# A change to a kernel

A Trainium2 kernel in Tile. Each change is traced through the code before it is run; then its result is given, and at the end why.

## The inputs

From the reference program:

~~~python
kernel_name = 'mk_adaln_d2_jaxref_r8_9d8ab7'
~~~

The reference program's inputs, by name, type and shape:

~~~text
L0_attn_x: float32 [8, 512, 128]
L0_attn_ln1_w: float32 [128]
L0_attn_ln1_b: float32 [128]
L0_attn_ln2_w: float32 [128]
L0_attn_ln2_b: float32 [128]
L0_attn_q_w: float32 [128, 128]
L0_attn_q_b: float32 [128]
L0_attn_k_w: float32 [128, 128]
L0_attn_k_b: float32 [128]
L0_attn_v_w: float32 [128, 128]
L0_attn_v_b: float32 [128]
L0_attn_o_w: float32 [128, 128]
L0_attn_o_b: float32 [128]
L0_attn_in_proj_w: float32 [128, 512]
L0_attn_conv_w: float32 [256, 4]
L0_attn_conv_b: float32 [256]
L0_attn_x_proj_w: float32 [256, 40]
L0_attn_dt_w: float32 [8, 256]
L0_attn_dt_b: float32 [256]
L0_attn_A_log: float32 [256, 16]
L0_attn_D_param: float32 [256]
L0_attn_ssm_out_w: float32 [256, 128]
L0_attn_mix_weight: float32 [128]
L0_attn_ffn_w1: float32 [128, 512]
L0_attn_ffn_b1: float32 [512]
L0_attn_ffn_w2: float32 [512, 128]
L0_attn_ffn_b2: float32 [128]
L0_ffn_Wr1: float32 [128, 32]
L0_ffn_br1: float32 [32]
L0_ffn_Wr2: float32 [32, 8]
L0_ffn_br2: float32 [8]
L0_ffn_Ws1: float32 [128, 512]
L0_ffn_bs1: float32 [512]
L0_ffn_Ws2: float32 [512, 128]
L0_ffn_bs2: float32 [128]
L0_ffn_We1: float32 [8, 128, 512]
L0_ffn_be1: float32 [8, 512]
L0_ffn_We2: float32 [8, 512, 128]
L0_ffn_be2: float32 [8, 128]
L0_c: float32 [8, 128]
L0_wmod: float32 [128, 768]
L1_attn_Wq: float32 [128, 128]
L1_attn_bq: float32 [128]
L1_attn_Wk: float32 [128, 128]
L1_attn_bk: float32 [128]
L1_attn_Wv: float32 [128, 128]
L1_attn_bv: float32 [128]
L1_ffn_W_r: float32 [128, 128]
L1_ffn_W_k: float32 [128, 128]
L1_ffn_W_v: float32 [128, 128]
L1_ffn_mu_r: float32 [128]
L1_ffn_mu_k: float32 [128]
L1_c: float32 [8, 128]
L1_wmod: float32 [128, 768]
~~~

## The kernel

This version passes the check below. Parts that the changes do not touch are left out, as marked.

~~~python
from contextlib import ExitStack
from itertools import chain
import concourse.bass as bass
import concourse.tile as tile
from concourse import mybir
from concourse._compat import with_exitstack
F32 = mybir.dt.float32
BF16 = mybir.dt.bfloat16
U32 = mybir.dt.uint32
AF = mybir.ActivationFunctionType
ALU = mybir.AluOpType
AX = mybir.AxisListType
PSUM = bass.MemoryType.PSUM
DRAM = bass.MemoryType.DRAM
P = 128
NB = 8
T = 512
NTT = T // P
C = 128
NH, HD = 16, 8
NG = NH // 4
HV = HD + 1
DI, DS, DC, DR = 256, 16, 4, 8
NDI = DI // P
NE = 8
# ... lines 26 to 28 left out
PADS = 65 - NB
NEG = -1.0e30
EPS = 1e-5
MIX, REST, SECOND = range(3)
_VEC = [
    ("ln1_w", 1), ("ln1_b", 1), ("ln2_w", 1), ("ln2_b", 1), ("q_b", NG), ("k_b", NG),
    ("o_b", 1), ("conv_w", NDI * DC), ("conv_b", NDI), ("dt_b", NDI), ("A_log", NDI * DS),
    ("D", NDI), ("mix", 1), ("ffn_b1", NFF), ("ffn_b2", 1), ("br1", 1),
    ("b1", (NE + 1) * NFF), ("b2", NE + 1), ("mu_r", 1), ("mu_k", 1),
]
_WA = [
    ("q", NG * P), ("k", NG * P), ("v", NH * HV), ("o", NG * C), ("in", 2 * DI),
    ("xp", NDI * 80), ("so", NDI * C), ("f1", FF), ("f2", NFF * C), ("r1", 32),
]
# ... lines 43 to 49 stand in the diff
    at, out = 0, {}
    for name, n in spec:
        out[name] = (at, at + n)
        at += n
    return out, at
VEC, NVEC = _cols(_VEC)
# ... lines 56 to 59 left out
MSK, NMSK = _cols(_MASK)
# ... lines 61 to 78 left out
):
    nc = tc.nc
    const = ctx.enter_context(tc.tile_pool(name="const", bufs=1))
    pmm = ctx.enter_context(tc.tile_pool(name="pmm", bufs=3, space=PSUM))
    dram = ctx.enter_context(tc.tile_pool(name="dram", bufs=2, space=DRAM))
    io = ctx.enter_context(tc.tile_pool(name="io", bufs=1))
    lnp = ctx.enter_context(tc.tile_pool(name="lnp", bufs=1))
# ... lines 86 to 93 left out
    wr2_sb = const.tile([32, NE], F32, name="wr2_sb")
# ... lines 95 to 97 left out
    def cv(name, j=0, n=1):
        a, _ = VEC[name]
        return vec_sb[:, a + j : a + j + n]
    def cw(name):
        a, b = WA[name]
        return wa_sb[:, a:b]
    def cc(name):
        a, b = CST[name]
        return cst_sb[:, a:b]
    def crow(name):
        a, b = ROW[name]
# ... lines 109 to 114 stand in the diff
    nc.vector.tensor_copy(ident_b, ident)
    masks_b = const.tile([P, NMSK], BF16, name="masks_b")
    mask_b, maskT_b = (masks_b[:, a:b] for a, b in (MSK["mask"], MSK["maskT"]))
    own = const.tile([P, 10 + NG + NDI * DS + NB], F32, name="own")
    qb_s = own[:, 10 : 10 + NG]
    A_sb = own[:, 10 + NG : 10 + NG + NDI * DS].rearrange("p (c n) -> p c n", c=NDI)
    alpha, beta, ob_a = (own[:, k : k + 1] for k in range(1, 4))
    omu = own[:, 4:6]
    mhalf = own[:, 6:10]
    nc.gpsimd.memset(mhalf, -0.5)
    xT = const.tile([P, NB, T], F32, name="xT")
    def mm_tile(name):
        return pmm.tile([P, 512], F32, tag="mm", name=name)
    mods = []
    with tc.tile_pool(name="modp", bufs=1) as modp:
# ... lines 130 to 132 left out
        for l in range(2):
            wm = modp.tile([P, 6, C], F32, name=f"wm{l}")
            nc.sync.dma_start(out=wm, in_=wmod[l].rearrange("p (j c) -> p j c", j=6))
            ct = modp.tile([P, NB], F32, name=f"ct{l}")
# ... lines 137 to 158 left out
    def mod(l, j, b):
        return mods[l][:, j, b : b + 1]
# ... lines 161 to 171 left out
    def weave(*parts):
        live = []
        for k, (pieces, whole, begin, end) in enumerate(parts):
            live.append([begin, k, iter(pieces), (end - begin) / whole])
        while live:
            part = min(live)
            cost = next(part[2], None)
            if cost is None:
                live.remove(part)
            else:
                part[0] += cost * part[3]
    marks = []
    def mark(ins):
        marks[:] = [ins.ins]
    def paced(pieces):
        pieces, cost = iter(pieces), 0.0
        while cost is not None:
            if marks:
                with tc.issue_after(marks[0]):
                    cost = next(pieces, None)
            else:
                cost = next(pieces, None)
            if cost is not None:
                yield cost
# ... lines 196 to 213 stand in the diff
        for j, (_, lo) in enumerate(blocks):
# ... lines 215 to 221 stand in the diff
        sd = lnp.tile([P, NTT], F32, tag=f"ln_r{lane}", name=f"{name}_r")
# ... lines 223 to 229 stand in the diff
                rps[:, k : lo + P],
                lhsT=sd[:, j : j + 1].to_broadcast([P, P]),
                rhs=ident[:, k - lo :],
                start=True,
                stop=True,
            )
# ... lines 236 to 243 stand in the diff
    NQ = NB // 2
    wb_sb = const.tile([P, NWB], F32, name="wb_sb")
    at2 = []
    def cwb(name):
        lo, hi = WB[name]
        return wb_sb[:, lo:hi]
    def half(k):
        return slice(U * k, U * k + U)
    def attention2(s, at):
        hT = at.tile([P, 2, T], F32, tag="pr", name=f"hT{s}", bufs=2)[:, 0, :]
        yield from layernorm(hT, xT[:, s, :], mod(1, 1, s), mod(1, 0, s), f"lnc{s}", SECOND)
        kv = at.tile([P, NB, 2, C], F32, tag="kv", name=f"kv{s}", bufs=1)
        q = at.tile([P, NQ, C], F32, tag="q2", name=f"q2_{s}", bufs=1)
        bias = crow("qkv_b").unsqueeze(1)
        for i0 in range(0, NB, 2):
            ps = mm_tile(f"kv{s}_{i0}")
            for i in range(2):
                for k in range(2):
                    nc.tensor.matmul(
                        ps[half(k), 2 * C * i : 2 * C * (i + 1)],
                        lhsT=hT[:, (i0 + i) * U : (i0 + i + 1) * U],
                        rhs=cwb("qkv")[:, C:],
                        start=True,
                        stop=True,
                    )
            nc.vector.tensor_add(
                kv[:, i0 : i0 + 2, :, :].rearrange("p i k c -> p i (k c)"),
                ps.rearrange("p (i c) -> p i c", i=2),
                bias[:, :, C:].to_broadcast([P, 2, 2 * C]),
            )
            yield 0.9
        ps = mm_tile(f"q2{s}")
        for i in range(NQ):
            for k in range(2):
                nc.tensor.matmul(
                    ps[half(k), C * i : C * (i + 1)],
                    lhsT=hT[:, (NQ * k + i) * U : (NQ * k + i + 1) * U],
                    rhs=cwb("qkv")[:, :C],
                    start=True,
                    stop=True,
                )
        nc.vector.tensor_add(
            q, ps.rearrange("p (i c) -> p i c", i=NQ), bias[:, :, :C].to_broadcast([P, NQ, C])
        )
        yield 0.9
        yield from paced(attended(s, at, q, kv))
    def attended(s, at, q, kv):
        sc = at.tile([P, NQ, NB, H1], F32, tag="sc", name=f"sc{s}", bufs=1)
        def summed(last):
            i, pr = last
# ... lines 294 to 300 left out
        for i in range(NQ):
            pr = at.tile([P, NB, C], F32, tag="pr", name=f"pr{s}_{i}", bufs=2)
# ... lines 303 to 310 left out
        scale = float(D1) ** -0.5
# ... lines 312 to 317 left out
        nc.scalar.activation(sc, sc, AF.Exp, scale=scale)
        nc.scalar.activation(mx, mx, AF.Exp, scale=-scale)
        sm = at.tile([P, NQ, H1], F32, tag="sm", name=f"sm{s}", bufs=1)
        nc.vector.tensor_reduce(sm, sc.rearrange("p i j h -> p i h j"), AX.X, ALU.add)
        nc.vector.scalar_tensor_tensor(
            sm, mx, float(PADS), sm, op0=ALU.mult, op1=ALU.add
# ... lines 324 to 326 left out
        ao = at.tile([P, NQ, C], F32, tag="ao", name=f"ao1_{s}", bufs=1)
        def gathered(last):
            i, pr = last
            nc.vector.tensor_reduce(ao[:, i, :], pr.rearrange("p j c -> p c j"), AX.X, ALU.add)
        last = None
        for i in range(NQ):
            pr = at.tile([P, NB, C], F32, tag="pr", name=f"pv{s}_{i}", bufs=2)
            s4 = [P, NB, H1, D1]
            nc.gpsimd.tensor_mul(
                pr.rearrange("p j (h d) -> p j h d", d=D1),
                kv[:, :, 1, :].rearrange("p j (h d) -> p j h d", d=D1),
                sc[:, i, :, :].unsqueeze(3).to_broadcast(s4),
            )
            if last:
                gathered(last)
# ... lines 342 to 347 stand in the diff
                out=kept[NQ * k : NQ * (k + 1)].rearrange("i u c -> u i c"), in_=ao[half(k)]
            )
        at2.append(kept)
    def load_x(b):
        xin = io.tile([P, NTT, C], F32, tag="xio", name=f"xin{b}")
        nc.sync.dma_start(out=xin, in_=x[b].rearrange("(j p) c -> p j c", p=P))
        ps = mm_tile(f"xT{b}")
        for j in range(NTT):
            nc.tensor.transpose(ps[:, j * P : (j + 1) * P], xin[:, j, :], ident)
        nc.scalar.copy(xT[:, b, :], ps)
    with ExitStack() as l0:
# ... lines 359 to 362 left out
        ssm = l0.enter_context(tc.tile_pool(name="ssm", bufs=2))
        wk = l0.enter_context(tc.tile_pool(name="wk", bufs=2))
        a2 = l0.enter_context(tc.tile_pool(name="a2", bufs=2))
        mpad = const.tile([P, NTT, 4, 32], F32, name="mpad")
        nc.gpsimd.memset(mpad, 0.0)
        def quadrant(i):
            return slice(32 * i, 32 * i + 32)
        def attention(b):
            h, xn = ready[b]
            va = act.tile([P, NTT, NH * HV + 32 - HV], F32, tag="va", name=f"va{b}", bufs=2)
            nc.gpsimd.memset(va[:, :, NH * HV :], 0.0)
            for j0 in range(0, NTT, 2):
                ps = mm_tile(f"v{b}_{j0}")
                for j in range(2):
                    nc.tensor.matmul(
                        ps[:, j * NH * HV : (j + 1) * NH * HV],
                        lhsT=xn[:, (j0 + j) * P : (j0 + j + 1) * P],
                        rhs=cw("v"),
# ... lines 381 to 383 left out
                nc.vector.tensor_add(
                    va[:, j0 : j0 + 2, : NH * HV],
                    ps[:, : 2 * NH * HV].rearrange("p (j c) -> p j c", j=2),
                    crow("v_b").unsqueeze(1).to_broadcast([P, 2, NH * HV]),
                )
                yield 0.6
            qTs, kTs, sums, avs = {}, {}, {}, {}
            def projections(g):
                ps = mm_tile(f"q{b}_{g}")
                nc.tensor.matmul(
                    ps, lhsT=cw("q")[:, g * P : (g + 1) * P], rhs=xn, start=True, stop=True
                )
                qT = act.tile([P, T], F32, tag="qT", name=f"qT{b}_{g}", bufs=2)
                nc.scalar.activation(qT, ps, AF.Identity, bias=qb_s[:, g : g + 1], scale=qscale)
                yield 0.9
                ps = mm_tile(f"k{b}_{g}")
                nc.tensor.matmul(
# ... lines 401 to 447 stand in the diff
                    nc.tensor.transpose(
                        ps[:, qi * P : (qi + 1) * P],
                        mpad[:, qi, :, :].rearrange("p i d -> p (i d)"),
                        ident,
                    )
                mark(nc.vector.tensor_add(qTs[g], qTs[g], ps))
# ... lines 454 to 486 stand in the diff
                a = sums.pop(g)
                dps = mm_tile(f"den{b}_{g}")
                for j in range(NTT):
                    nc.tensor.matmul(
                        dps[:, 4 * j : 4 * j + 4],
# ... lines 492 to 496 left out
                rd = wk.tile([P, NTT * 4], F32, tag="rd", name=f"rd{b}_{g}")
                nc.vector.reciprocal(rd, dps[:, : NTT * 4])
                yield 0.9
                rps = mm_tile(f"rb{b}_{g}")
                for j in range(NTT):
                    for i in range(4):
                        nc.tensor.matmul(
                            rps[quadrant(i), j * P : (j + 1) * P],
                            lhsT=rd[:, 4 * j + i : 4 * j + i + 1].to_broadcast([P, 32]),
                            rhs=ident,
                            start=True,
                            stop=True,
# ... lines 509 to 544 stand in the diff
            for c in range(NDI):
                ps = mm_tile(f"xs{b}_{c}")
                nc.tensor.matmul(
                    ps, lhsT=cw("in")[:, c * P : (c + 1) * P], rhs=xn, start=True, stop=True
                )
                t = act.tile([P, T], F32, tag=f"xc{c}", name=f"xc{b}_{c}")
                nc.vector.tensor_scalar(
                    t, ps, cv("conv_w", c * DC + DC - 1), cv("conv_b", c), ALU.mult, ALU.add
                )
                for j in range(1, DC):
                    nc.vector.scalar_tensor_tensor(
                        t[:, j:],
                        ps[:, : T - j],
                        cv("conv_w", c * DC + DC - 1 - j),
                        t[:, j:],
                        op0=ALU.mult,
                        op1=ALU.add,
                    )
                xc.append(t)
                yield 0.9
            for c in range(NDI):
                ps = mm_tile(f"z{b}_{c}")
# ... lines 567 to 580 left out
            for c in range(NDI):
                nc.tensor.matmul(
                    ps[:80, :],
                    lhsT=cw("xp")[:, c * 80 : (c + 1) * 80],
                    rhs=xc[c],
# ... lines 586 to 588 left out
            xd = wk.tile([80, T], F32, tag="xd", name=f"xd_sb{b}", bufs=1)
            nc.scalar.copy(xd, ps[:80, :])
# ... lines 591 to 595 left out
            for c in range(NDI):
                ps = mm_tile(f"dt{b}_{c}")
# ... lines 598 to 600 left out
                    rhs=xd[0:DR, :],
                    start=True,
                    stop=True,
                )
                e = wk.tile([P, T], F32, tag="th", name=f"dte{b}_{c}")
# ... lines 606 to 612 stand in the diff
                nc.vector.scalar_tensor_tensor(e, w, -1.0, e, op0=ALU.add, op1=ALU.subtract)
                nc.gpsimd.tensor_sub(u, u, e)
                dt.append(u)
                dtx.append(w)
                yield 0.9
            yield 0.9
            for c in range(NDI):
                nc.scalar.activation(dtx[c], dtx[c], AF.Ln)
                nc.gpsimd.tensor_add(dt[c], dt[c], dtx[c])
                nc.gpsimd.tensor_mul(dtx[c], dt[c], xc[c])
            inputs[b] = xc, zs, bc, dt, dtx
        def ssm_scan(b, h, xc, zs, bc, dt, dtx):
            NN = 2
            units = [(n0, c) for n0 in range(0, DS, NN) for c in range(NDI)]
            das, bcs, summed = {}, {}, []
            def decays(n0, c):
                da = ssm.tile([P, NN, T], F32, tag="da", name=f"da{b}_{n0}_{c}", bufs=4)
                for n in range(NN):
                    nc.scalar.activation(
                        da[:, n, :], dt[c], AF.Exp, scale=A_sb[:, c, n0 + n : n0 + n + 1]
                    )
                das[n0, c] = da
            def add(n0, c, hs):
# ... lines 636 to 645 left out
            for u, (n0, c) in enumerate(units):
                if c == 0:
                    bcs = [
                        ssm.tile([P, NN, T], F32, tag=f"bc{k}", name=f"bc{b}_{n0}_{k}")
# ... lines 650 to 657 left out
                da = das.pop((n0, c))
# ... lines 659 to 676 left out
            for c in range(NDI):
                nc.gpsimd.tensor_mul(xc[c], xc[c], zs[c])
                yield 0.5
            yield 0.5
            ps = mm_tile(f"so{b}")
            for c in range(NDI):
                nc.tensor.matmul(
                    ps,
                    lhsT=cw("so")[:, c * C : (c + 1) * C],
                    rhs=xc[c],
# ... lines 687 to 689 left out
            nc.vector.scalar_tensor_tensor(h, ps, beta, h, op0=ALU.mult, op1=ALU.add)
            yield 1.0
        def head(b):
            load_x(b)
            yield 0.5
            h = act.tile([P, T], F32, tag="h", name=f"h{b}", bufs=3)
            yield from layernorm(h, xT[:, b, :], mod(0, 1, b), mod(0, 0, b), f"lna{b}", MIX)
            xn = act.tile([P, T], F32, tag="xn", name=f"xn{b}", bufs=2)
            yield from layernorm(xn, h, cv("ln1_w"), cv("ln1_b"), f"ln1{b}", MIX)
# ... lines 699 to 705 stand in the diff
                nc.tensor.matmul(
                    ps, lhsT=cw("f1")[:, m * P : (m + 1) * P], rhs=h2, start=True, stop=True
                )
                t = wk.tile([P, T], F32, tag="hid", name=f"hid{b}_{m}", bufs=4)
                nc.scalar.activation(t, ps, AF.Gelu, bias=cv("ffn_b1", m))
                hid.append(t)
            yield 3.4
            ps = mm_tile(f"f2{b}")
            for m in range(NFF):
                nc.tensor.matmul(
                    ps,
                    lhsT=cw("f2")[:, m * C : (m + 1) * C],
                    rhs=hid[m],
                    start=(m == 0),
                    stop=(m == NFF - 1),
                )
            nc.vector.scalar_tensor_tensor(h, ps, cv("ffn_b2"), h, op0=ALU.add, op1=ALU.add)
            nc.vector.scalar_tensor_tensor(
                xT[:, b, :], h, mod(0, 2, b), xT[:, b, :], op0=ALU.mult, op1=ALU.add
# ... lines 725 to 731 stand in the diff
            nc.tensor.matmul(ps[:32, :], lhsT=cw("r1"), rhs=hm, start=True, stop=True)
            r1 = wk.tile([32, T], F32, tag="tr", name=f"r1_sb{b}", bufs=1)
            nc.scalar.activation(r1, ps[:32, :], AF.Relu, bias=cv("br1")[:32])
            yield 0.9
            ps = mm_tile(f"lg{b}")
            for j in range(NTT):
                nc.tensor.matmul(
                    ps[:, j * NE : (j + 1) * NE],
# ... lines 740 to 744 left out
            sh = [P, NTT, NE]
            def wide(t):
                return t.unsqueeze(2).to_broadcast(sh)
            def over(t):
                return t.unsqueeze(1).to_broadcast(sh)
            lg = wk.tile(sh, F32, tag="lg", name=f"lg_sb{b}", bufs=1)
            nc.vector.tensor_add(
                lg, ps[:, : NTT * NE].rearrange("p (j e) -> p j e", j=NTT), over(crow("br2"))
            )
            st = wk.tile([P, 6, NTT], F32, tag="rst", name=f"rst{b}")
# ... lines 755 to 793 left out
        def experts(b, hm, we):
            acc = wk.tile([P, T], F32, tag="moe", name=f"moe{b}", bufs=1)
            wd = None
            for e in range(NE + 1):
                we1 = wk.tile([P, FF], F32, tag="we1", name=f"we1{b}_{e}")
                nc.sync.dma_start(out=we1, in_=w1[:, e, :])
                we2 = wk.tile([P, NFF, C], F32, tag="we2", name=f"we2{b}_{e}")
# ... lines 801 to 826 left out
                if e:
                    nc.vector.scalar_tensor_tensor(
                        wb, ps, cv("b2", e), wb, op0=ALU.add, op1=ALU.mult
                    )
                    nc.gpsimd.tensor_add(acc, acc, wb)
                else:
                    nc.vector.tensor_scalar(acc, ps, cv("b2", 0), None, ALU.add)
                yield 3.4
            nc.vector.scalar_tensor_tensor(
                xT[:, b, :], acc, mod(0, 5, b), xT[:, b, :], op0=ALU.mult, op1=ALU.add
            )
        ready, inputs, routed = {}, {}, {}
        nc.sync.dma_start(out=wb_sb, in_=wb)
        def finish(b, h):
            yield from tail(b, h)
            yield from experts(b, *routed.pop(b))
        def some(pieces, n):
            for _ in range(n):
                cost = next(pieces, None)
                if cost is None:
                    break
# ... lines 848 to 862 stand in the diff
                    parts.append((attention2(b - 2, a2), 23.4, 0.0, 1.0))
# ... lines 864 to 872 stand in the diff
            pl1 = l0.enter_context(tc.tile_pool(name="pl1", bufs=5, space=PSUM))
# ... lines 874 to 884 stand in the diff
            def eights(i):
                return xT[:, i, :].rearrange("p (u s) -> p s u", s=NB)
            def rows(t):
# ... lines 888 to 898 stand in the diff
                nc.tensor.matmul(ps, lhsT=cwb("k"), rhs=t[1], start=True, stop=True)
                nc.vector.tensor_scalar(t[1], ps, 0.0, None, ALU.max)
                nc.scalar.activation(t[1], t[1], AF.Square)
                ps = l1_tile(f"cr{name}")[:, :n]
                nc.tensor.matmul(ps, lhsT=cwb("r"), rhs=t[0], start=True, stop=True)
                nc.scalar.activation(r, ps, AF.Tanh, scale=0.5)
                yield 1.8
                ps = l1_tile(f"cv{name}")[:, :n]
                nc.tensor.matmul(ps, lhsT=cwb("v"), rhs=t[1], start=True, stop=True)
                nc.vector.scalar_tensor_tensor(r, r, 1.0, ps, op0=ALU.add, op1=ALU.mult)
                yield 0.9
            def stored(name, r, n, o, outs):
                ps = l1_tile(f"oT{name}")
                for j in range(n):
                    nc.tensor.transpose(
                        ps[:, j * P : (j + 1) * P], r[:, j * P : (j + 1) * P], ident
                    )
# ... lines 916 to 930 stand in the diff
                    nc.tensor.transpose(ps[:, j * P : (j + 1) * P], ai[:, j, :], ident)
                nc.tensor.transpose(ps[:, N - U : N], ai[:U, LAST // 2, :], ident[:U, :U])
                nc.vector.scalar_tensor_tensor(
                    xa.rearrange("p (s u) -> p s u", u=U),
                    ps[:, :N].rearrange("p (s u) -> p s u", u=U),
                    mod(1, 2, i),
                    eights(i)[:, :LAST, :],
                    op0=ALU.mult,
                    op1=ALU.add,
                )
                yield 0.9
# ... lines 942 to 966 stand in the diff
                        if cost is None:
# ... lines 968 to 1002 stand in the diff
                nc.scalar.copy(past[:, :, 1, 1:], now[:, :, 0, : U - 1])
                yield 0.9
            def closed(k):
                four = slice(NQ * k, NQ * (k + 1))
# ... lines 1007 to 1037 stand in the diff
    out[..., :HD] = w.reshape(w.shape[:-1] + (NH, HD))
    return out.reshape(w.shape[:-1] + (NH * n,))
def _columns(v):
    return v.reshape(-1, P).T
def _rows(w):
    return w.reshape(-1, P, w.shape[-1]).transpose(1, 0, 2).reshape(P, -1)
def _constants():
    import numpy as np
    c = np.zeros((P, NCST), np.float32)
    def put(name, a):
        lo, hi = CST[name]
# ... lines 1049 to 1055 stand in the diff
def _masks():
    import numpy as np
    at = np.arange(P)
    m = np.where(at[None, :] > at[:, None], NEG, 0.0).astype(np.float32)
    return np.concatenate([m, m.T], axis=1)
def _laid_out(g):
    import numpy as np
    def cat(spec, parts):
        out = np.concatenate([parts[name] for name, _ in spec], axis=1)
        assert out.shape[1] == sum(n for _, n in spec)
        return np.ascontiguousarray(out)
    k_b = _pad_heads(g["L0_attn_k_b"]).reshape(NH, 32)
    k_b[:, HD] = 1.0
    v_b = _pad_heads(g["L0_attn_v_b"], HV).reshape(NH, HV)
    v_b[:, HD] = 1.0
    br1 = np.zeros((P, 1), np.float32)
    br1[:32, 0] = g["L0_ffn_br1"]
    xp = g["L0_attn_x_proj_w"]
    xpw = np.zeros((DI, 80), np.float32)
# ... lines 1075 to 1077 left out
    b1 = np.concatenate([g["L0_ffn_bs1"][None], g["L0_ffn_be1"]])
# ... lines 1079 to 1123 left out
def kernel(**inputs):
# ... lines 1125 to 1131 left out
    for name, a in laid.items():
        arrays[f"in_{name}_dram"] = a
        args.append(
            nc.dram_tensor(
# ... lines 1136 to 1138 left out
    args.append(nc.dram_tensor("out_0_dram", (NB, T, C), F32, kind="ExternalOutput").ap())
# ... lines 1140 to 1143 left out
~~~

## The check

Each version is built for the chip and then run in the instruction-level simulator with its race detector on. The run must end, and the outputs must be finite and agree with the reference within bounds. A version can fail by a data race, a semaphore race, a deadlock, NaN or inf, wrong values, a read of memory that it has not written, or a refusal by the build. The simulator fills memory that was never written with NaN and refuses most reads of bytes that still belong to an earlier tile. Tile gives a tile its slot at its first write; tiles of one tag take their slots in the order in which the code first writes them, while other ready work may be reordered; a deadlock over slots is found when the kernel is built. The race detector takes semaphore waits and drains, with what follows from them, as order. Queue order serves between TensorE's matmuls and transposes, except in the row-tile case below; on another engine it does not order a compute instruction's write after an earlier compute instruction's read, whatever the distance. It also counts as data races, when nothing orders them, two engines on one PSUM bank and 32-partition quadrant, reads included; two matmuls from different row tiles of one tiling mode into one bank and quadrant; and two Pool instructions in which different Q7 cores both read or both write the same 16 partitions, the cores being counted from each operand's start partition. A wait on an engine's compute instruction covers its earlier compute instructions. Most reads of SBUF or PSUM bytes last written under another tensor's name are refused, padding included.

## Change 1, to the kernel above

~~~diff
--- before.py
+++ after.py
@@ -43,7 +43,7 @@
 _WB = [("qkv", 3 * C), ("r", C), ("k", C), ("v", C)]
 _ROW = [("v_b", NH * HV), ("br2", NE), ("qkv_b", 3 * C)]
 _CONST = [
-    ("ident", P), ("mean", P), ("den", 4), ("iota", NE),
+    ("ident", P), ("centre", P), ("mean", 1), ("den", 4), ("iota", NE),
 ]
 _MASK = [("mask", P), ("maskT", P)]
 def _cols(spec):
@@ -109,6 +109,7 @@
         return row_sb[:, a:b]
     ident = cc("ident")
     mean_w = cc("mean")
+    centre = cc("centre")
     den_w = cc("den")
     iota8 = cc("iota")
     ident_b = const.tile([P, P], BF16, name="ident_b")
@@ -196,18 +197,15 @@
     def alone(*parts):
         for _ in chain(*parts):
             pass
-    def normalised(src, name, lane, cost=0.9, n=T, ring=mm_tile):
+    def normalised(src, name, lane, cost=0.9, n=T, ring=mm_tile, wait=0.0):
         mps = ring(f"{name}_m")[:, :n]
-        d = lnp.tile([P, T], F32, tag=f"ln_d{lane}", name=f"{name}_d")[:, :n]
-        if len(src.shape) == 3:
-            mps, d = (t.rearrange("p (a b) -> p a b", a=src.shape[1]) for t in (mps, d))
-        nc.tensor.matmul(mps, lhsT=mean_w, rhs=src, start=True, stop=True)
-        nc.vector.tensor_sub(d, src, mps)
-        if len(src.shape) == 3:
-            d = d.rearrange("p a b -> p (a b)")
+        to = mps if len(src.shape) == 2 else mps.rearrange("p (a b) -> p a b", a=src.shape[1])
+        nc.tensor.matmul(to, lhsT=centre, rhs=src, start=True, stop=True)
         yield cost
         sq = lnp.tile([P, T], F32, tag=f"ln_s{lane}", name=f"{name}_s")
-        nc.scalar.activation(sq[:, :n], d, AF.Square)
+        nc.scalar.activation(sq[:, :n], mps, AF.Square)
+        d = lnp.tile([P, T], F32, tag=f"ln_d{lane}", name=f"{name}_d")[:, :n]
+        nc.scalar.copy(d, mps)
         yield cost
         vps = ring(f"{name}_v")
         blocks = [(k, min(k, n - P)) for k in range(0, n, P)]
@@ -215,7 +213,7 @@
             nc.tensor.matmul(
                 vps[:, j : j + 1],
                 lhsT=sq[:, lo : lo + P],
-                rhs=mean_w[:, 0:1],
+                rhs=mean_w,
                 start=True,
                 stop=True,
             )
@@ -223,7 +221,7 @@
         nj = len(blocks)
         nc.vector.tensor_scalar(sd[:, :nj], vps[:, :nj], EPS, None, ALU.add)
         nc.gpsimd.tensor_tensor(sd[:, :nj], sd[:, :nj], mhalf[:, :nj], ALU.pow)
-        yield cost
+        yield cost + wait
         rps = ring(f"{name}_rb")
         for j, (k, lo) in enumerate(blocks):
             nc.tensor.matmul(
@@ -236,8 +234,8 @@
         nc.vector.tensor_mul(d, d, rps[:, :n])
         yield cost
         return d
-    def layernorm(dst, src, scale, bias, name, lane, cost=0.9, n=T, ring=mm_tile):
-        d = yield from normalised(src, name, lane, cost, n, ring)
+    def layernorm(dst, src, scale, bias, name, lane, cost=0.9, n=T, ring=mm_tile, wait=0.0):
+        d = yield from normalised(src, name, lane, cost, n, ring, wait)
         nc.scalar.activation(dst, d, AF.Identity, bias=bias, scale=scale)
         yield cost
     U = T // NB
@@ -342,6 +340,9 @@
             last = i, pr
             yield 1.6
         gathered(last)
+        if s == NB - 1:
+            at2.append(ao)
+            return
         kept = dram.tile([NB, U, C], F32, tag=f"ao{s}", name=f"kept{s}", bufs=1)
         for k in range(2):
             nc.sync.dma_start(
@@ -401,47 +402,52 @@
                     ps, lhsT=cw("k")[:, g * P : (g + 1) * P], rhs=xn, start=True, stop=True
                 )
                 kT = act.tile([P, T], F32, tag="kT", name=f"kT{b}_{g}", bufs=2)
-                mark(nc.vector.tensor_scalar(kT, ps, cv("k_b", g), None, ALU.add))
+                nc.scalar.activation(kT, ps, AF.Identity, bias=cv("k_b", g))
                 qTs[g], kTs[g] = qT, kT
                 yield 0.9
-            def products(name, n, d, mask, lhs, rhs):
+            def products(name, mask, parts):
                 tiles = [
                     psc.tile([P, 2, 512], F32, tag="sc", name=f"{name}_{pr}") for pr in range(2)
                 ]
-                for i in range(4):
-                    nc.tensor.matmul(
-                        tiles[i // 2][:, i % 2, :n],
-                        lhsT=lhs[quadrant(i)],
-                        rhs=rhs[quadrant(i)],
-                        start=True,
-                        stop=False,
-                    )
-                for i in range(4):
-                    nc.tensor.matmul(
-                        tiles[i // 2][:, i % 2, d : d + P],
-                        lhsT=ident_b,
-                        rhs=mask,
-                        start=False,
-                        stop=True,
-                    )
+                for c0, n, d, lhs, rhs in parts:
+                    for i in range(4):
+                        nc.tensor.matmul(
+                            tiles[i // 2][:, i % 2, c0 : c0 + n],
+                            lhsT=lhs[quadrant(i)],
+                            rhs=rhs[quadrant(i)],
+                            start=True,
+                            stop=False,
+                        )
+                    for i in range(4):
+                        nc.tensor.matmul(
+                            tiles[i // 2][:, i % 2, d : d + P],
+                            lhsT=ident_b,
+                            rhs=mask,
+                            start=False,
+                            stop=True,
+                        )
                 return tiles
-            def maxima(g, qi):
+            STEPS = ((0, 1), (2,), (3,))
+            def maxima(g, step):
                 qT, kT = qTs[g], kTs[g]
-                n = (qi + 1) * P
-                tiles = products(
-                    f"s{b}_{g}_{qi}", n, qi * P, mask_b, qT[:, qi * P : n], kT[:, :n]
-                )
-                for pr in range(2):
-                    mark(
-                        nc.vector.tensor_reduce(
-                            mpad[:, qi, 2 * pr : 2 * pr + 2, HD : HD + 1],
-                            tiles[pr][:, :, :n],
-                            AX.X,
-                            ALU.max,
-                            negate=True,
+                parts, c0 = [], 0
+                for qi in STEPS[step]:
+                    n = (qi + 1) * P
+                    parts.append((c0, n, c0 + qi * P, qT[:, qi * P : n], kT[:, :n]))
+                    c0 += n
+                tiles = products(f"s{b}_{g}_{step}", mask_b, parts)
+                for qi, (a, n, _, _, _) in zip(STEPS[step], parts):
+                    for pr in range(2):
+                        mark(
+                            nc.vector.tensor_reduce(
+                                mpad[:, qi, 2 * pr : 2 * pr + 2, HD : HD + 1],
+                                tiles[pr][:, :, a : a + n],
+                                AX.X,
+                                ALU.max,
+                                negate=True,
+                            )
                         )
-                    )
-                yield 0.6 + 0.25 * (qi + 1)
+                yield 0.6 + 0.25 * c0 / P
             def shifts(g):
                 ps = mm_tile(f"mT{b}_{g}")
                 for qi in range(NTT):
@@ -454,33 +460,39 @@
                 avs[g] = pacc.tile([P, T], F32, tag="acc", name=f"av{b}_{g}")
                 yield 1.2
             exs = {}
-            def exponentials(g, kj):
+            def exponentials(g, step):
                 qT, kT = qTs[g], kTs[g]
-                n = T - kj * P
-                tiles = products(
-                    f"e{b}_{g}_{kj}", n, 0, maskT_b, kT[:, kj * P : (kj + 1) * P], qT[:, kj * P :]
-                )
+                parts, c0 = [], 0
+                for qi in reversed(STEPS[len(STEPS) - 1 - step]):
+                    kj = NTT - 1 - qi
+                    n = T - kj * P
+                    parts.append((c0, n, c0, kT[:, kj * P : (kj + 1) * P], qT[:, kj * P :]))
+                    c0 += n
+                tiles = products(f"e{b}_{g}_{step}", maskT_b, parts)
                 ex = []
                 for pr in range(2):
-                    t = wk.tile([P, 2, T], F32, tag="ex", name=f"ex{b}_{g}_{kj}_{pr}")
-                    nc.scalar.activation(t[:, :, :n], tiles[pr][:, :, :n], AF.Exp)
+                    t = wk.tile([P, 2, T], F32, tag="ex", name=f"ex{b}_{g}_{step}_{pr}")
+                    nc.scalar.activation(t[:, :, :c0], tiles[pr][:, :, :c0], AF.Exp)
                     ex.append(t)
-                exs[g, kj] = ex
-                yield 0.6 + 0.25 * (NTT - kj)
-            def values(g, kj):
-                ex = exs.pop((g, kj))
-                n = T - kj * P
-                for i in range(4):
-                    c0 = (4 * g + i) * HV
-                    nc.tensor.matmul(
-                        avs[g][quadrant(i), kj * P :],
-                        lhsT=va[:, kj, c0 : c0 + 32],
-                        rhs=ex[i // 2][:, i % 2, :n],
-                        start=(kj == 0),
-                        stop=(kj == NTT - 1),
-                    )
-                if kj == NTT - 1:
-                    a = act.tile([P, T], F32, tag="at", name=f"at{b}_{g}", bufs=2)
+                exs[g, step] = ex
+                yield 0.6 + 0.25 * c0 / P
+            def values(g, step):
+                ex, c0 = exs.pop((g, step)), 0
+                for qi in reversed(STEPS[len(STEPS) - 1 - step]):
+                    kj = NTT - 1 - qi
+                    n = T - kj * P
+                    for i in range(4):
+                        at = (4 * g + i) * HV
+                        nc.tensor.matmul(
+                            avs[g][quadrant(i), kj * P :],
+                            lhsT=va[:, kj, at : at + 32],
+                            rhs=ex[i // 2][:, i % 2, c0 : c0 + n],
+                            start=(kj == 0),
+                            stop=(kj == NTT - 1),
+                        )
+                    c0 += n
+                if step == len(STEPS) - 1:
+                    a = act.tile([P, T], F32, tag="at", name=f"at{b}_{g}", bufs=3)
                     nc.scalar.copy(a, avs.pop(g))
                     sums[g] = a
             def projected(g):
@@ -509,36 +521,44 @@
                         )
                 mark(nc.vector.tensor_mul(a, a, rps))
                 yield 0.9
+                sums[g] = a
+                if g % 2 == 0:
+                    return
                 ps = mm_tile(f"ao{b}_{g}")
-                nc.tensor.matmul(
-                    ps, lhsT=cw("o")[:, g * C : (g + 1) * C], rhs=a, start=True, stop=True
-                )
-                if g == 0:
+                for k in (g - 1, g):
+                    nc.tensor.matmul(
+                        ps,
+                        lhsT=cw("o")[:, k * C : (k + 1) * C],
+                        rhs=sums.pop(k),
+                        start=(k == g - 1),
+                        stop=(k == g),
+                    )
+                if g == 1:
                     ao = wk.tile([P, T], F32, tag="th", name=f"ao_sb{b}")
                     nc.scalar.activation(ao, ps, AF.Identity, bias=ob_a, scale=alpha)
                     nc.gpsimd.tensor_add(h, h, ao)
                 else:
                     nc.vector.scalar_tensor_tensor(h, ps, alpha, h, op0=ALU.mult, op1=ALU.add)
-                yield 0.9
+                yield 1.8
             yield from projections(0)
-            for qi in range(NTT):
-                yield from maxima(0, qi)
+            for k in range(len(STEPS)):
+                yield from maxima(0, k)
             for g in range(NG):
                 yield from shifts(g)
                 others = chain(
                     projections(g + 1) if g + 1 < NG else (), projected(g - 1) if g else ()
                 )
-                for k in range(NTT):
+                for k in range(len(STEPS)):
                     yield from exponentials(g, k)
                     next(others, None)
                     if g + 1 < NG and k:
                         alone(maxima(g + 1, k - 1))
                     values(g, k)
-                    yield 0.6 + 0.25 * k
+                    yield 0.85 + 0.25 * k
                     next(others, None)
+                if g + 1 < NG:
+                    yield from maxima(g + 1, len(STEPS) - 1)
                 alone(others)
-                if g + 1 < NG:
-                    yield from maxima(g + 1, NTT - 1)
             yield from projected(NG - 1)
         def ssm_inputs(b, xn):
             xc, zs = [], []
@@ -606,7 +626,7 @@
                 nc.scalar.activation(e, ps, AF.Abs, bias=cv("dt_b", c))
                 nc.scalar.activation(e, e, AF.Exp, scale=-1.0)
                 u = act.tile([P, T], F32, tag=f"dt{c}", name=f"dtu{b}_{c}")
-                nc.vector.tensor_scalar(u, ps, cv("dt_b", c), 0.0, ALU.add, ALU.max)
+                nc.scalar.activation(u, ps, AF.Relu, bias=cv("dt_b", c))
                 w = act.tile([P, T], F32, tag=f"dtx{c}", name=f"dtw{b}_{c}")
                 nc.gpsimd.tensor_scalar(w, e, 1.0, 1.0, ALU.add, ALU.mult)
                 yield 0.9
@@ -699,7 +719,7 @@
             ready[b] = (h, xn)
         def tail(b, h):
             h2 = wk.tile([P, T], F32, tag="tr", name=f"h2{b}", bufs=1)
-            yield from layernorm(h2, h, cv("ln2_w"), cv("ln2_b"), f"ln2{b}", REST, 1.4)
+            yield from layernorm(h2, h, cv("ln2_w"), cv("ln2_b"), f"ln2{b}", REST, 1.4, wait=1.6)
             hid = []
             for m in range(NFF):
                 ps = mm_tile(f"f1{b}_{m}")
@@ -725,7 +745,9 @@
             )
             yield 3.4
             hm = act.tile([P, T], F32, tag="hm", name=f"hm{b}")
-            yield from layernorm(hm, xT[:, b, :], mod(0, 4, b), mod(0, 3, b), f"lnb{b}", REST, 1.4)
+            yield from layernorm(
+                hm, xT[:, b, :], mod(0, 4, b), mod(0, 3, b), f"lnb{b}", REST, 1.4, wait=1.6
+            )
             yield from routing(b, hm)
         def routing(b, hm):
             ps = mm_tile(f"r1{b}")
@@ -848,15 +870,15 @@
                 yield cost
         def after(b):
             yield from ssm_inputs(b, ready[b][1])
-        BEGUN = 8
+        BEGUN = 7
         ahead = attention(0)
         alone(head(0), after(0), some(ahead, BEGUN))
         with tc.manual_schedule(engines={mybir.EngineType.PE, mybir.EngineType.Activation, mybir.EngineType.DVE}):
             behind = None
             for b in range(NB):
                 h = ready[b][0]
-                parts = [(ahead, 47.5, 0.0, 1.0)]
-                parts.append((paced(ssm_scan(b, h, *inputs.pop(b))), 19.3, 0.0, 0.83))
+                parts = [(ahead, 42.7, 0.0, 1.0)]
+                parts.append((paced(ssm_scan(b, h, *inputs.pop(b))), 19.3, 0.0, 0.88))
                 if b + 1 < NB:
                     parts.append((head(b + 1), 9.5, 0.1, 0.55))
                 if b >= 2:
@@ -864,9 +886,9 @@
                 if b + 1 < NB:
                     parts.append((after(b + 1), 8.0, 0.8, 0.97))
                     ahead = attention(b + 1)
-                    parts.append((some(ahead, BEGUN), 7.9, 0.85, 1.0))
+                    parts.append((some(ahead, BEGUN), 7.3, 0.85, 1.0))
                 if behind:
-                    parts.append((behind, 88.3, 0.0, 1.0))
+                    parts.append((behind, 91.5, 0.0, 1.0))
                 weave(*parts)
                 behind = finish(b, h)
             banks.close()
@@ -874,11 +896,19 @@
             def l1_tile(name):
                 return pl1.tile([P, 512], F32, tag="mm", name=name)
             LAST = NB - 1
-            def kept2(name, tag, pool, bufs):
+            def halves_of(pool, tag, name, bufs):
                 t = pool.tile([P, 2, T], F32, tag=tag, name=name, bufs=bufs)
+                return t[:, 0, :], t[:, 1, :]
+            def kept2(name):
+                t = wk.tile([P, 2, T], F32, tag="ex", name=name)
                 return t.rearrange("p k t -> p (k t)").rearrange("p (i k u) -> p i k u", k=2, u=U)
-            now, past = kept2("now", "ex", wk, 2), kept2("past", "ex", wk, 2)
-            x2 = kept2("x2", "da", ssm, 4)
+            now, past = kept2("now"), kept2("past")
+            x7, x0 = (
+                act.tile([P, T], F32, tag=f"xc{k}", name=f"xz{k}").rearrange(
+                    "p (i u) -> p i u", u=U
+                )
+                for k in range(2)
+            )
             nc.vector.memset(past[:, :, 1, 0:1], 0.0)
             gate = own[:, 10 + NG + NDI * DS :]
             nc.vector.tensor_scalar(gate, mods[1][:, 5, :], 0.5, None, ALU.mult)
@@ -888,11 +918,12 @@
                 return t.rearrange("(u s) c -> u s c", s=NB)
             def mixed_channels(name, n, cur, prev, t, r):
                 for k, mu in enumerate(("mu_r", "mu_k")):
-                    nc.gpsimd.tensor_scalar(
-                        t[k], prev, omu[:, k : k + 1], 0.0, ALU.mult, ALU.add
-                    )
+                    tk = t[k] if len(cur.shape) == 2 else t[k].rearrange(
+                        "p (a b) -> p a b", a=cur.shape[1]
+                    )
+                    nc.scalar.activation(tk, prev, AF.Identity, scale=omu[:, k : k + 1])
                     nc.vector.scalar_tensor_tensor(
-                        t[k], cur, cv(mu), t[k], op0=ALU.mult, op1=ALU.add
+                        tk, cur, cv(mu), tk, op0=ALU.mult, op1=ALU.add
                     )
                 yield 0.9
                 ps = l1_tile(f"ck{name}")[:, :n]
@@ -916,15 +947,20 @@
                 nc.scalar.copy(o[:, :n, :], ps[:, : n * P].rearrange("p (j c) -> p j c", c=C))
                 for k in range(2):
                     nc.sync.dma_start(out=outs[k], in_=o[half(k), :n, :])
+            def late(tag, name):
+                return act.tile([P, T], F32, tag=tag, name=name)
+            def fetched(i0):
+                two = halves_of(ssm, "bc0", f"ai{i0}", 2)
+                for i, ai in zip((i0, i0 + 1), two):
+                    ai = ai.rearrange("p (j c) -> p j c", c=C)
+                    for s in range(LAST):
+                        nc.sync.dma_start(out=ai[half(s % 2), s // 2, :], in_=at2[s][i])
+                    fetch[i] = ai
+            fetch = {}
             def mixing(i, lane):
                 N = LAST * U
                 M = N - U
-                ai, o = (
-                    t.rearrange("p (j c) -> p j c", c=C)
-                    for t in halves_of(ssm, "bc0", f"ai{i}", 2)
-                )
-                for s in range(LAST):
-                    nc.sync.dma_start(out=ai[half(s % 2), s // 2, :], in_=at2[s][i])
+                ai = fetch.pop(i)
                 xa, hp = (t[:, :N] for t in halves_of(ssm, "da", f"xa{i}", 4))
                 ps = l1_tile(f"aoT{i}")
                 for j in range(LAST // 2):
@@ -942,25 +978,27 @@
                 yield from layernorm(
                     hp, xa, mod(1, 4, i), mod(1, 3, i), f"lnd{i}", lane, 0.9, N, l1_tile
                 )
-                nc.scalar.copy(x2[:, i, 1, :], xa[:, :U])
+                nc.scalar.copy(x0[:, i, :], xa[:, :U])
                 nc.scalar.copy(now[:, i, 1, :], hp[:, :U])
                 nc.scalar.copy(past[:, i, 0, :], hp[:, N - U :])
                 t = [v[:, :M] for v in halves_of(ssm, "hs", f"mix{i}", 3)]
-                r = ssm.tile([P, 2, T], F32, tag="bc1", name=f"rg{i}")[:, 0, :M]
+                r = late(f"zs{i % 2}", f"rg{i}")[:, :M]
                 yield from mixed_channels(i, M, hp[:, U:], hp[:, :M], t, r)
                 nc.vector.scalar_tensor_tensor(
                     r, r, gate[:, i : i + 1], xa[:, U:], op0=ALU.mult, op1=ALU.add
                 )
                 yield 0.9
+                o = late(f"dt{i % 2}", f"xout{i}").rearrange("p (j c) -> p j c", c=C)
                 stored(
                     i, r, M // P, o, [rows(out[i])[:, 1 + k : LAST : 2, :] for k in range(2)]
                 )
                 yield 0.9
-            def halves_of(pool, tag, name, bufs):
-                t = pool.tile([P, 2, T], F32, tag=tag, name=name, bufs=bufs)
-                return t[:, 0, :], t[:, 1, :]
-            def pair(i, lanes):
-                both = [mixing(i, lanes[0]), mixing(i + 1, lanes[1])]
+            def pair(i):
+                both = [mixing(i, MIX), mixing(i + 1, REST)]
+                for k in range(2):
+                    yield next(both[k])
+                if i + 2 < NB:
+                    fetched(i + 2)
                 while both:
                     for m in both[:]:
                         cost = next(m, None)
@@ -968,35 +1006,35 @@
                             both.remove(m)
                         else:
                             yield cost
+            def through(sp):
+                yield from attention2(sp, a2)
+                fetched(0)
             SHARE = 4
             weave(
-                (behind, 88.3, 0.0, 1.0),
+                (behind, 91.5, 0.0, 1.0),
                 (
-                    chain(
-                        attention2(LAST - 1, a2),
-                        *(pair(i, (MIX, SECOND)) for i in range(0, SHARE, 2)),
-                    ),
-                    23.4 + 11 * SHARE, 0.0, 1.0,
+                    chain(through(LAST - 1), *(pair(i) for i in range(0, SHARE, 2))),
+                    23.4 + 11.7 * SHARE, 0.0, 1.0,
                 ),
             )
             def wide(j):
                 return mods[1][:, j, :].unsqueeze(2).to_broadcast([P, NB, U])
             def closing():
-                ai = ssm.tile([P, 2, T], F32, tag="bc0", name="ai_z")[:, 0, :]
-                ai = ai.rearrange("p (j c) -> p j c", c=C)
-                nc.sync.dma_start(
-                    out=ai, in_=at2[LAST].rearrange("(j i) u c -> (i u) j c", i=2)
-                )
                 ps = l1_tile("aoT_z")
                 for j in range(NQ):
-                    nc.tensor.transpose(ps[:, j * P : (j + 1) * P], ai[:, j, :], ident)
-                xz = x2[:, :, 0, :]
-                nc.vector.tensor_mul(xz, ps.rearrange("p (i u) -> p i u", u=U), wide(2))
+                    nc.tensor.transpose(ps[:, j * P : (j + 1) * P], at2[LAST][:, j, :], ident)
+                def queries(t):
+                    return t.rearrange("p (k j) u -> p j k u", k=2)
+                nc.vector.tensor_mul(
+                    queries(x7), ps.rearrange("p (j k u) -> p j k u", k=2, u=U), queries(wide(2))
+                )
                 nc.vector.tensor_add(
-                    xz, xz, xT.rearrange("p i (u s) -> p i u s", s=NB)[:, :, :, LAST]
-                )
-                yield 0.9
-                d = yield from normalised(xz, "lnz", SECOND, 0.9, T, l1_tile)
+                    x7, x7, xT.rearrange("p i (u s) -> p i u s", s=NB)[:, :, :, LAST]
+                )
+                yield 0.9
+                d = yield from normalised(
+                    x7.rearrange("p i u -> p (i u)"), "lnz", SECOND, 0.9, T, l1_tile
+                )
                 d = d.rearrange("p (i u) -> p i u", u=U)
                 nc.vector.tensor_mul(d, d, wide(4))
                 nc.vector.tensor_add(now[:, :, 0, :], d, wide(3))
@@ -1007,31 +1045,34 @@
                 def flat(t):
                     return t[:, four].rearrange("p i k u -> p (i k u)")
                 t = halves_of(ssm, "hs", f"mix_z{k}", 3)
-                r, o = halves_of(ssm, "bc1", f"rg_z{k}", 2)
+                r = late(f"zs{k}", f"rg_z{k}")
                 yield from mixed_channels(f"_z{k}", T, flat(now), flat(past), t, r)
                 r3 = r.rearrange("p (i c) -> p i c", i=NQ)
                 nc.vector.tensor_mul(
                     r3, r3, gate[:, four].unsqueeze(2).to_broadcast([P, NQ, 2 * U])
                 )
-                nc.vector.tensor_add(r, r, flat(x2))
-                yield 0.9
+                for j, x in enumerate((x7, x0)):
+                    r2 = r3[:, :, j * U : (j + 1) * U]
+                    nc.vector.tensor_add(r2, r2, x[:, four])
+                yield 0.9
+                o = late(f"dt{k}", f"xout_z{k}").rearrange("p (j c) -> p j c", c=C)
                 stored(
-                    f"_z{k}", r, NQ, o.rearrange("p (j c) -> p j c", c=C),
+                    f"_z{k}", r, NQ, o,
                     [
                         out[four].rearrange("i (u s) c -> u s i c", s=NB)[:, s]
                         for s in (LAST, 0)
                     ],
                 )
                 yield 0.9
-        weave(
-            (attention2(LAST, a2), 23.4, 0.0, 1.0),
-            (
-                chain(*(pair(i, (MIX, REST)) for i in range(SHARE, NB, 2))),
-                11 * (NB - SHARE), 0.0, 1.0,
-            ),
-        )
-        alone(closing())
-        weave((closed(0), 4.5, 0.0, 1.0), (closed(1), 4.5, 0.0, 1.0))
+            weave(
+                (attention2(LAST, a2), 23.4, 0.0, 1.0),
+                *(
+                    (pair(i), 23.4, 0.15 + 0.45 * k, 0.7 + 0.45 * k)
+                    for k, i in enumerate(range(SHARE, NB, 2))
+                ),
+            )
+            alone(closing())
+            weave((closed(0), 4.5, 0.0, 1.0), (closed(1), 4.5, 0.0, 1.0))
 def _pad_heads(w, n=32):
     import numpy as np
     out = np.zeros(w.shape[:-1] + (NH, n), w.dtype)
@@ -1049,7 +1090,8 @@
         c[: a.shape[0], lo:hi] = a
     at = np.arange(P)
     put("ident", np.eye(P))
-    put("mean", np.full((P, P), 1.0 / P))
+    put("centre", np.eye(P) - 1.0 / P)
+    put("mean", np.full((P, 1), 1.0 / P))
     put("den", at[:, None] == 32 * np.arange(4)[None, :] + HD)
     put("iota", np.tile(np.arange(NE), (P, 1)))
     return c
~~~

### Trace

1. Hunks in order.
- Constants: `mean` shrinks to one column, `centre` = I − 1/P is added.
- `normalised`: the matmul gives the centred value; ScalarE squares and copies `mps`; `wait` is a cost only.
- `attention2`: for s = 7, `ao` stays in SBUF, tag `ao`, bufs=1.
- `projections`: `kT` bias moves to ScalarE.
- `products`, `maxima`, `exponentials`, `values`: three steps; blocks share a `psc` bank; tag `at` goes to bufs=3.
- `projected`: `o` matmuls accumulate in pairs.
- Head loop: `alone(others)` moves after the last `maxima`.
- `u` becomes a Relu on ScalarE.
- BEGUN 8 to 7, weights.
- Layer 1: `x7`, `x0` on tags `xc0`, `xc1`; `r` on `zs`, `o` on `dt`; `fetched` on `bc0`; lanes MIX, REST; last weave runs two pairs with `attention2(7)`.

2. `normalised`. `centre` is symmetric, so `centre.T @ src` = src − mean over partitions. `sq` and `d` both read `mps` from ScalarE only, one engine on the bank. `rhs=mean_w` is [P,1], matching `vps[:, j : j + 1]`. `mps` now lives across one yield in the 3-slot `mm` ring; its readers wait on the matmul and the lane's `ln_s`, `ln_d` slots.

3. `products`, step (0,1). Parts: (c0 0, n 128, d 0) and (c0 128, n 256, d 256); 384 ≤ 512 columns. Does the second `start=True` spoil part one? The Trainium skill, PSUM — Partial Sum Buffer, states it clears bits, not data. Part one's group is closed by its mask matmul before then; part two's mask adds at 256..384, where its bits were just set. Reductions read 0..128 and 128..384.
Row tiles: bank i gets quadrant i, then a full-K mask matmul, then quadrant i again. Within the 32-row mode each bank sees one row tile only, `tiles[i // 2][:, i % 2]`.

4. `exponentials`/`values`. Step 0: qi 3, kj 0, n 512. Step 1: qi 2, kj 1, n 384. Step 2: reversed (0,1) gives kj 2 (c0 0, n 256, d 0) and kj 3 (c0 256, n 128, d 256). Exp covers `:384`, all written. `values` walks the same offsets, `start` at kj 0, `stop` at kj 3, and copies at step 2.

5. Head loop. `others` gets six `next` calls. For g = 1: two yields from `projections(2)`, then `projected(0)`; `kTs[g+1]` is set at the second call, in k = 0, before `maxima(g + 1, 0)` at k = 1. `projected(0)` yields at least twice then returns, keeping `sums[0]`. For g = 2, `projected(1)` pops 0 and 1; the `at` tiles fit bufs=3. `at` 3 is written in g = 3 after tile 0's reader was issued in g = 2. `projected(3)` pops 2 and 3. `mpad` rewrites come after `shifts(g)` read it. `g == 1` adds `ob_a` once.
BEGUN: two `v` yields, two projections, three maxima = 7; `shifts(0)` stays in the main weave.

6. Relu(ps + dt_b) equals add then max 0. `scale=omu[:, k : k + 1]` is a [P,1] pointer, legal for an activation.

7. `x7`, `x0` slots. `xc{c}` tiles of b = 7 are last read in `ssm_scan(7)`, issued in the b loop. `x0` is first written after that. `zs`, `dt` likewise are free by then; `act`'s default bufs is in lines left out. With one slot, `rg{i}` on `zs{i % 2}` needs `rg{i-2}` released by `stored`.

8. `fetched` ring, `bc0`, 2 slots. `fetched(0)` after `attention2(6)`, when `at2[0..6]` exist. `pair(0)` runs the first piece of both mixings, whose transposes are the only readers of `ai`, then `fetched(2)`. `pair(2)` fetches 4. Partitions 64..127 of `ai[:, 3]` are unwritten, and the read is `ai[:U, LAST // 2, :]`.

9. Last weave. pair(4) runs 0.15 to 0.7, pair(6) 0.6 to 1.15, both declared 23.4, step 0.55/23.4 = 0.0235 per cost unit. True cost of one `mixing`: 0.9 (xa) + 5×0.9 (layernorm) + 0.9 + 1.8 + 0.9 (mixed) + 0.9 + 0.9 = 10.8; the five yields of a layernorm agree with `head` = 0.5 + 2×4.5 = 9.5. A pair costs 21.6, so pair(4) ends at 0.15 + 0.508 = 0.658. At 0.6 it has spent 0.45/0.0235 = 19.15: a part runs while its position is under 0.6. Cumulative in issue order: 1.8 (xa), 10.8 (layernorm), 12.6, 16.2, 18.0 (both `cv`), 18.9 (gate 4), 19.8 (gate 5, position 0.615). At 18.9 the position is 0.594, so gate 5 runs too.

10. pair(6) starts at 0.6: first piece of `mixing(6)` writes `xa6` on `da` (4 slots: xa4, xa5 live, their last readers, the gates, issued). Position 0.621. pair(4) at 0.615 runs `stored(4)`, to 0.636. pair(6) runs `mixing(7)` first piece, 0.642. pair(4) runs `stored(5)`. `fetch[6]`, `fetch[7]` were filled early in pair(4). `hs` tiles mix4, mix5 have finished reading before mix6. `rg6`, `xout6` come after `stored(4)`. Lanes MIX and REST: pair(4)'s layernorms ended at 10.8, long before pair(6)'s begin. The overlap holds no slot cycle.

11. SHARE weave. `behind` = `finish(7)` uses lane REST in `tail`, and pairs 0, 2 now use REST too, with `lnp` at bufs=1. Do they overlap? The chain has scale 1/70.2; pair(0) begins near 23.4/70.2 = 0.333, which is 30.5 units of `behind`. `tail`: layernorm 5×1.4 + 1.6 = 8.6, then 3.4 + 3.4, second layernorm 8.6, ending at 24.0, position 0.262. Experts are 9×2×3.4 = 61.2 plus 0.5 at `e == 1`, and routing is 6.3: 24 + 6.3 + 61.7 = 92.0, close to the constant 91.5. `tail` has left REST before `mixing(1)` enters. `now` and `past` take both `ex` slots of `wk`; attention(7) is finished.

12. `ao` for s = 7 is the last tile of its tag and is read by `closing`. Layout: partition half k, column i holds query NQ·k + i. The transpose gives columns (j, k, u); `queries(x7)` maps index (k j) to 4k + j, the same query. `wide(2)` is rearranged alike; operands have three free dims, a stride-0 last dim on the broadcast. `x7` is contiguous, so `(i u)` merges. The last weave moved inside `manual_schedule`; it is still in `l0`, where `a2` and `act` are open.

13. `closed`. `flat(now)` order per i is k = 0 (s = 7), k = 1 (s = 0); `enumerate((x7, x0))` adds x7 to columns 0..64 and x0 to 64..128. `x0[:, i]` is written for all eight i before the read. `stored` outs `(LAST, 0)` match.

14. Space. `at` grows by 2 KiB a partition; `centre` adds 4 bytes net. The total cannot be formed from the printed lines. `x2` no longer takes a `da` slot.

15. Weighing. No printed line gives a certain fault. Possible ones: SBUF overflow from the third `at` slot; a slot cycle on `mm` under `manual_schedule` with changed weights, since `mps` is held a yield longer and `rps` follows later; a simulator objection to the second `start=True` in a shared bank. The riskiest new access is part two of `products` in a bank holding part one; the mask loop's `stop=True` inside the `parts` loop closes part one first. The version is expected to pass.

Verdict before the run: it passes the check (chance of passing: 66 in 100).

### Result

The version deadlocked.

~~~text
DeadlockException: Deadlock detected!
Tile we10_2_1943 (needed by I-1944, InstDMACopy from kernel.py::821) is waiting for a slot of tag 'we1' of pool 'wk' (bufs=2); all of that tag's slots are held by we10_0_1713, we10_1_1836.
Tile we20_2_1945 (needed by I-1946, InstDMACopy from kernel.py::823) is waiting for a slot of tag 'we2' of pool 'wk' (bufs=2); all of that tag's slots are held by we20_0_1715, we20_1_1838.
Tile va2_2409 (needed by I-2410, InstMemset from kernel.py::374) is waiting for a slot of tag 'va' of pool 'act' (bufs=2); all of that tag's slots are held by va0_294, va1_1145.
Tile xin3_2763 (needed by I-2764, InstDMACopy from kernel.py::354) is waiting for a slot of tag 'xio' of pool 'io' (bufs=1); all of that tag's slots are held by xin2_1425.
Tile xc1_0_1083 (needed by I-1084, InstTensorScalarPtr from kernel.py::571) is waiting for a slot of tag 'xc0' of pool 'act' (bufs=1); all of that tag's slots are held by xc0_0_236.
Tile so0_1127 (needed by I-1128, InstMatmult from kernel.py::703) is waiting for a slot of tag 'mm' of pool 'pmm' (bufs=3); all of that tag's slots are held by rb0_2_1088, xs1_0_1081, xs1_1_1120.
If the tiles on a line above must be live at the same time, raise bufs= for their tag or give some of them another tag.
  line 1182, in kernel: with tile.TileContext(nc) as tc:
~~~

## Trying a fix

The message shows xc1_0 (I-1084) waiting for the one xc0 slot, held by xc0_0, while so0 (I-1128) waits for an mm slot held by xs1_0, xs1_1 and rb0_2. The so0 matmul reads xc0_0. The reader of xs1_0 is I-1084 on DVE; in the fixed DVE order the readers of rb0_2 (1088) and xs1_1 (1120) follow it, so the ring closes. With end 0.88, ssm_scan(0) reaches so0, 1.0 unit before its end if its pieces sum to the declared 19.3, at 0.88 - 0.88/19.3 = 0.834. after(1) issues xs1_0 at 0.8 and xs1_1 at 0.819. With 0.83, so0 comes at 0.787. The line with 0.88 set it off. A repair must issue so0 before after(b + 1); delaying after would crowd attention's begun pieces, so the end is restored.

~~~diff
--- before.py
+++ after.py
@@ -879,5 +879,5 @@
                 h = ready[b][0]
                 parts = [(ahead, 42.7, 0.0, 1.0)]
-                parts.append((paced(ssm_scan(b, h, *inputs.pop(b))), 19.3, 0.0, 0.88))
+                parts.append((paced(ssm_scan(b, h, *inputs.pop(b))), 19.3, 0.0, 0.83))
                 if b + 1 < NB:
                     parts.append((head(b + 1), 9.5, 0.1, 0.55))
~~~

The scan and after(b + 1) regain the relative positions of the passing version in every weave: so0 at 0.787 precedes xs1_0 at 0.8, so xc0_0 can be released. The other waits for we1, we2, va and xio look like followers of the stopped engines. Risk remains from what the early failure hid: mps held over a yield in the three-slot mm ring, shared PSUM banks in products, and the new layer 1 slots. At most two mps holds overlap by the declared costs. Chance of passing: 77 in 100.

The patched version passed the check.

The run confirms that ending the scan at 0.83 removes the deadlock; the patched version was not run on a chip. The patch cures the fault for the check and gives up only the scan's stretch to 0.88. The 0.834 and 0.787 rest on the declared 19.3, since most of the scan's pieces are left out. Beginning `after(b + 1)` at 0.84 is another place by the same arithmetic, but no run tried it. The word "must" in the attempt is too strict: `so0` has to be issued while an `mm` slot can still come free, and coming before all of `after(b + 1)` is one way to ensure that.

## Why change 1 failed

The rule comes from the code and the message: the last reader of a one-slot tile, if it is issued after the writer of the tag's next tile, must not need a slot that the blocked writer keeps from being freed. Issuing the reader first avoids this. Before the change, the end of 0.83 against the begin of 0.8 in `after(b + 1)` gave that order, by a margin of 0.013.

On a chip. The build stops while the instructions are being ordered, so no program exists and nothing reaches a chip.

The trace in hindsight. No step placed the scan's pieces in the weave of the main `b` loop. Step 1 filed the edit under "BEGUN 8 to 7, weights". Steps 9 to 11 worked out positions only for the layer-1 weaves.

Step 7 looked at tag `xc` only for `x7` and `x0`: "`xc{c}` tiles of b = 7 are last read in `ssm_scan(7)`". The handover between the `xc0` tiles of one `b` and the next went unexamined. The sign was in the printed parts list: the scan's end moved, and the begin of `after(b + 1)` did not.

Step 15 listed "a slot cycle on `mm` under `manual_schedule` with changed weights" as possible. It blamed `mps`, which holds none of the three slots in the message, and then forecast a pass.

Step 14's count is right: `mean` at 128 columns becomes `centre` plus `mean` at 129, which is 4 bytes net. Space plays no part in the message.

To carry over. When a change moves a begin, end or total in a hand-woven issue order, compute where the last reader of each single-slot tile falls against the first writer of the tag's next tile. Count the PSUM ring slots that stay held meanwhile, both by the blocked writer's inputs, as with `xs1_0`, and by tiles whose readers come behind the writer in its engine's fixed order, as with `rb0_2` and `xs1_1`.
